# A change to a kernel

A Trainium2 kernel in raw Bass. Each change is traced through the code before it is run; then its result is given, and at the end why.

## The inputs

From the reference program:

~~~python
kernel_name = 'mk_adj_preln_d4_adj_r2_be23f4'
~~~

The reference program's inputs, by name, type and shape:

~~~text
x: float32 [16, 512, 384]
adj: bool [16, 512, 512]
L0_gnn_W: float32 [12, 384, 32]
L0_gnn_b: float32 [32]
L0_gnn_w_src: float32 [12, 32, 1]
L0_gnn_w_dst: float32 [12, 32, 1]
L0_gnn_H_w: float32 [384, 384]
L0_gnn_H_b: float32 [384]
L1_gnn_Wq: float32 [384, 384]
L1_gnn_bq: float32 [384]
L1_gnn_Wk: float32 [384, 384]
L1_gnn_bk: float32 [384]
L1_gnn_Wv: float32 [384, 384]
L1_gnn_bv: float32 [384]
L1_gnn_Wf: float32 [384, 384]
L1_gnn_bf: float32 [384]
L2_gnn_W: float32 [12, 384, 32]
L2_gnn_b: float32 [32]
L2_gnn_w_src: float32 [12, 32, 1]
L2_gnn_w_dst: float32 [12, 32, 1]
L2_gnn_H_w: float32 [384, 384]
L2_gnn_H_b: float32 [384]
L3_gnn_W: float32 [12, 384, 32]
L3_gnn_b: float32 [32]
L3_gnn_w_src: float32 [12, 32, 1]
L3_gnn_w_dst: float32 [12, 32, 1]
L3_gnn_H_w: float32 [384, 384]
L3_gnn_H_b: float32 [384]
~~~

## The kernel

This version passes the check below. Parts that the changes do not touch are left out, as marked.

~~~python
from contextlib import ExitStack
import concourse.bass as bass
from concourse import mybir
F32 = mybir.dt.float32
F32R = mybir.dt.float32r
BF16 = mybir.dt.bfloat16
U8 = mybir.dt.uint8
ALU = mybir.AluOpType
ACT = mybir.ActivationFunctionType
AX_X = mybir.AxisListType.X
P = 128
B = 16
N = 512
D = 384
NT = N // P
KC = D // P
H = 12
E = D // H
PAIRS = H // 2
MH = 6
MD = D // MH
EPS = 1e-5
NEG = -9000000000000000.0
Q0, Q1, Q2, Q3 = 0, 32, 64, 96
TASKS = 17
T_HNT, T_H = 0, 3
T_HT = (7, 9, 10)
T_Z = (8, 13, 14, 16)
T_D, T_S, T_COL = 11, 12, 15
SLOT_TASKS = ((0, 1, 2), (3, 4), (5, 6), (7, 8, 9, 10), (11, 12, 13), (14, 15, 16))
HC = P // E
ROWS = Q3
UNITS = MH * NT
MPAIRS = MH // 2
MTASKS = (("hT", 0), ("hT", 1), ("hT", 2), ("q", 0), ("v", 0), ("k", 0), ("v", 1), ("q", 1), ("v", 2),
          ("k", 1), ("v", 3), ("q", 2), ("k", 2))
MT = len(MTASKS)
SPLIT = tuple(n for n, (kind, c) in enumerate(MTASKS) if kind in "qk")
TASK_AT = {10: 0, 11: 1, 12: 2, 13: 3, 14: 4, 16: 5, 17: 6, 19: 7, 21: 8, 22: 9}
LATE_AT = {0: 10, 1: 11, 3: 12}
M_FIRST = 6
AT_STATS = 5
TURN = 3
AT_PV = 9 + TURN
OUT_AT = {6: 0, 7: 1, 8: 2, 10: 3}
CUT = 11
def program(nc, x, adj, adj_t, gat_w, gat_bias, gat_ws, wq, wk, wv, wf, mha_bias, mha_bf, out, passes=("g0", "m", "g2")):
    ctx = ExitStack()
    with ctx:
        def sb(name, shape, dt=F32):
            return ctx.enter_context(nc.sbuf_tensor(name, shape, dt))
        def sem(name):
            return ctx.enter_context(nc.semaphore(name))
        xin = sb("xin", [P, 2, NT, D])
        hn = sb("hn", [P, NT, D])
        hnT = sb("hnT", [P, KC, N])
        hn1 = sb("hn1", [P, NT, D])
        skip = sb("skip", [P, 2, NT, D])
        with nc.sbuf_tensor("gate", [P, 2, NT, D], F32) as gate:
            pass
        q_parts = sb("q_parts", [P, MH, N], F32R)
        with nc.sbuf_tensor("vals", [P, 2, NT, H, 64], F32) as vals:
            pass
        k_parts = sb("k_parts", [P, 2, MH, N], F32R)
        hb = sb("hb", [P, NT, D])
        thT = sb("thT", [P, KC, N])
        ucol = sb("ucol", [P, 2, NT, H])
        dcol = sb("dcol", [P, NT, H])
        wts = sb("wts", [P, 2, 2, NT, N])
        accT = sb("accT", [P, 2, N])
        rcp = sb("rcp", [P, NT, 2])
        o1 = sb("o1", [P, 2, NT, D])
        ex = sb("ex", [P, NT, D])
        res = sb("res", [P, NT, D])
        rows = sb("rows", [P, N])
        vrow = sb("vrow", [P, N])
        vparts = sb("vparts", [P, 2, N], F32R)
        maskb = sb("maskb", [P, 2, NT, N], U8)
        wcat = sb("wcat", [P, KC, 2 * D])
        wcol = sb("wcol", [P, KC, 2])
        wsd = sb("wsd", [P, KC, 2, 32])
        wts_row = wts[0:1, :, :, :, :].rearrange("p r a t n -> p (r a t n)")
        biasf = wts_row[:, 0:6 * D].rearrange("p (k d) -> p k d", k=3)
        biasp = wts_row[:, 6 * D:7 * D].bitcast(BF16).rearrange("p (k d) -> p k d", k=1)
        brow = sb("brow", [P, 2 * D], BF16)
        nb1 = sb("nb1", [P, 1])
        onesb = sb("onesb", [P, P], BF16)
        ident = sb("ident", [P, P])
# ... lines 89 to 114 left out
        banks = [ctx.enter_context(nc.psum_tensor(f"bank{i}", [P, 512], F32))[:, :] for i in range(8)]
# ... lines 116 to 141 left out
        task_done = sem("task_done")
        task_free = sem("task_free")
        dmax_done = sem("dmax_done")
        dmax_scaled = sem("dmax_scaled")
# ... lines 146 to 192 left out
        def nodes(ap):
            return ap.rearrange("(t p) d -> p t d", p=P)
        def met(eng):
            eng.sem_inc(waits_met[eng.engine], 1)
        def first_graphs_stored(eng, graphs, n):
            if not isinstance(graphs, int) or graphs > 0:
                eng.wait_ge(stored, (graphs - B + n) * 16 + 1)
        def walk(eng, gat, mha):
            n = 0
            if "g0" in passes:
                gat(0, 0, x, 0)
                n += B
            if "m" in passes:
                mha(out if n else x, n)
                n += B
            if "g2" in passes:
                with eng.Fori(0, 2) as l:
                    gat(l * B + B, l + 1, out, n - B)
# ... lines 211 to 226 left out
        def gat_slots(eng, base, pre, slot, drain):
# ... lines 228 to 230 left out
            with eng.Fori(0, B // 2 - 1) as j:
                for s in range(2):
                    i = base + j * 2 + s
                    for p in range(3, PAIRS):
                        slot(i, s, p, True, 2)
                    for p in range(3):
                        slot(i + 1, 1 - s, p, True, 2)
            for p in range(3, PAIRS):
                slot(base + B - 2, 0, p, True, 1)
            for p in range(PAIRS):
                slot(base + B - 1, 1, p, True, 0)
            drain(base + B - 1, 1)
# ... lines 243 to 245 left out
            def load_mask(s, src):
                sp.dma_start(maskb[:, s], src.rearrange("(t p) n -> p t n", p=P)).then_inc(mask_in[s], 16)
# ... lines 248 to 251 left out
                def turn(i, k, s, more):
                    if more:
                        sp.wait_ge(skip_ready, i + 1)
                        met(sp)
                        sp.dma_start(xin[:, s], nodes(src[k + 2])).then_inc(x_in[s], 16)
                        sp.wait_ge(wts_ready, i * H + H)
                        met(sp)
                        load_mask(s, adj_t[k + 2])
                    sp.wait_ge(res_ready, i + 2)
                    met(sp)
                    sp.dma_start(nodes(out[k]), res[:, :, :]).then_inc(stored, 16)
# ... lines 263 to 273 left out
                def turn(i, s, more):
                    if more:
                        sp.wait_ge(m_hn_ready, i + 1)
                        met(sp)
                        sp.dma_start(xin[:, s], nodes(src[i + 2])).then_inc(x_in[s], 16)
                        sp.wait_ge(m_negm_ready, i + 1)
                        met(sp)
                        load_mask(s, adj[i + 2])
                    sp.wait_ge(m_out_read, i * NT + NT + 1)
                    met(sp)
                    sp.dma_start(nodes(out[i]), res[:, :, :]).then_inc(stored, 16)
                def next_x(i):
                    sp.wait_ge(stored, (i + before) * 16 + 17)
                    met(sp)
                    sp.dma_start(res[:, :, :], nodes(src[i + 1])).then_inc(m_x_in, 16)
# ... lines 289 to 299 left out
        def _(pe):
# ... lines 301 to 304 left out
            def task(i, s, k):
                bank = ring[(s * TASKS + k) % 2]
                if not (isinstance(i, int) and i == 0 and k < 2):
                    pe.wait_ge(task_free, i * TASKS + k - 1)
                if k < T_H:
                    if k == 0:
                        pe.wait_ge(hn_ready, i + 1)
                    for t in range(NT):
                        last = nc.tensor.transpose(bank[:, t * P:(t + 1) * P], hn[:, t, k * P:(k + 1) * P], ident[:, :])
                elif k < T_HT[0] or k in T_Z:
                    is_h = k < T_HT[0]
                    t = k - T_H if is_h else T_Z.index(k)
                    cols = slice(0, D) if is_h else slice(D, 2 * D)
                    if k == T_H:
                        pe.wait_ge(task_free, i * TASKS + T_H)
                    nc.tensor.matmul(bank[:, 0:D], onesb[:, :], brow[:, cols], start=True, stop=False)
                    for c in range(KC):
                        last = nc.tensor.matmul(bank[:, 0:D], hnT[:, c, t * P:(t + 1) * P], wcat[:, c, cols],
                                                start=False, stop=c == KC - 1)
                elif k in T_HT:
                    c = T_HT.index(k)
                    if c == 0:
                        pe.wait_ge(task_free, i * TASKS + k)
                    for t in range(NT):
                        last = nc.tensor.transpose(bank[:, t * P:(t + 1) * P], hb[:, t, c * P:(c + 1) * P], ident[:, :])
                elif k in (T_D, T_S):
                    if k == T_D:
                        pe.wait_ge(task_free, i * TASKS + k)
                    for c in range(KC):
                        last = nc.tensor.matmul(bank[32 * c:32 * c + 32, :], wsd[:, c, int(k == T_D), :], thT[:, c, :],
                                                start=True, stop=True, tile_position=(0, 32 * c))
                else:
                    pe.wait_ge(task_free, i * TASKS + T_D + 1)
                    for t in range(NT):
                        last = nc.tensor.transpose(bank[:, t * P:(t + 1) * P], rows[:, t * P:(t + 1) * P], ident[:, :])
                last.then_inc(task_done, 1)
            def broadcast_v(i, s, a):
                if a == 0:
                    pe.wait_ge(vlo_ready, i + 1)
                if not (isinstance(i, int) and i == 0 and a < 4):
                    pe.wait_ge(wts_ready, i * H + a - 3)
                nc.tensor.matmul(vbc[a % 4][:, :], sel[:, a, :], vparts[:, s, :], start=True, stop=True).then_inc(vbc_done, 1)
            def weighted_sums(i, s, p):
                pe.wait_ge(vals_ready, i + 1)
                pe.wait_ge(wts_ready, i * H + 2 * p + 2)
                if not (isinstance(i, int) and i == 0 and p < 1):
                    pe.wait_ge(acc_free, i * PAIRS + p + 1)
                for t in range(NT):
                    for a in range(2):
                        last = nc.tensor.matmul(acc[64 * a:64 * a + 64, :], vals[:, s, t, 2 * p + a, :],
                                                wts[:, p % 2, a, t, :], start=t == 0, stop=t == NT - 1,
                                                tile_position=(0, 64 * a))
                last.then_inc(acc_done, 1)
            def turn_back(i, p):
                pe.wait_ge(acc_free, i * PAIRS + p + 2)
                if not (isinstance(i, int) and i == 0 and p < 1):
                    pe.wait_ge(o1_ready, i * PAIRS + p + 1)
                for t in range(NT):
                    last = nc.tensor.transpose(back[:, t * P:(t + 1) * P], accT[:, p % 2, t * P:(t + 1) * P], ident[:, :])
                last.then_inc(back_done, 1)
            def gat(base, layer, src, off):
                def pre(i, s):
                    for k in range(TASKS):
                        if k == T_H:
                            pe.wait_ge(w_in, 64 * (layer + 1))
                            pe.wait_ge(bias_done, layer + 1)
                        if k == T_D:
                            pe.wait_ge(wprep_pool, layer + 1)
                            pe.wait_ge(sel_ready, 1)
                        task(i, s, k)
                    broadcast_v(i, s, 0)
                    broadcast_v(i, s, 1)
                def slot(i, s, p, prev, nxt):
                    if p >= 1:
                        weighted_sums(i, s, p - 1)
                    elif prev:
                        weighted_sums(i - 1, 1 - s, PAIRS - 1)
                    if p < PAIRS - 1:
                        broadcast_v(i, s, 2 * p + 2)
                        broadcast_v(i, s, 2 * p + 3)
                    for n, k in enumerate(SLOT_TASKS[p]):
                        if nxt:
                            task(i + 1, 1 - s, k)
                        if n == 0 and p >= 1:
                            turn_back(i, p - 1)
                        elif n == 0 and prev:
                            turn_back(i - 1, PAIRS - 1)
                    if p == PAIRS - 1 and nxt:
                        broadcast_v(i + 1, 1 - s, 0)
                        broadcast_v(i + 1, 1 - s, 1)
                def drain(i, s):
                    weighted_sums(i, s, PAIRS - 1)
                    turn_back(i, PAIRS - 1)
                gat_slots(pe, base, pre, slot, drain)
            def mha(src, before):
                def mtask(i, s, n):
                    kind, c = MTASKS[n]
                    bank = mring[n % 2]
                    if not (isinstance(i, int) and i == 0 and n < 2):
                        pe.wait_ge(m_task_free, i * MT + (n - 1 if n >= 2 else 0))
                        if n < 2:
                            pe.wait_ge(m_split, i * len(SPLIT))
                        elif n - 2 in SPLIT:
                            pe.wait_ge(m_split, i * len(SPLIT) + SPLIT.index(n - 2) + 1)
                    if kind == "hT":
                        if c == 0:
                            pe.wait_ge(m_hn_ready, i + 1)
                        for t in range(NT):
                            last = nc.tensor.transpose(bank[:, t * P:(t + 1) * P], hn[:, t, c * P:(c + 1) * P], ident[:, :])
                    elif kind == "v":
                        for k in range(KC):
                            last = nc.tensor.matmul(bank[:, 0:D], hnT[:, k, c * P:(c + 1) * P], mwv[:, k, :],
                                                    start=k == 0, stop=k == KC - 1)
                    else:
                        w = mwq if kind == "q" else mwk
                        if n == SPLIT[0]:
                            pe.wait_ge(m_task_free, i * MT + KC)
                        for k in range(KC):
                            last = nc.tensor.matmul(bank[:, :], w[:, k, c * P:(c + 1) * P], hnT[:, k, :],
                                                    start=k == 0, stop=k == KC - 1)
                    last.then_inc(m_task_done, 1)
                def score(i, u):
                    h, t = u // NT, u % NT
                    if u % 8 == 0:
                        pe.wait_ge(m_split, i * len(SPLIT) + 2 * (h // 2) + 2)
                        pe.wait_ge(m_k_doubled, i * MPAIRS + h // 2 + 1)
                    if not (isinstance(i, int) and i == 0 and u < 2):
                        pe.wait_ge(m_masked, i * UNITS + u - 1)
                    for part in range(2):
                        last = nc.tensor.matmul(s_ps[u % 2][:, :], q_parts[:, h, t * P:(t + 1) * P], k_parts[:, part, h, :],
                                                start=part == 0, stop=part == 1)
                    last.then_inc(m_score_done, 1)
                def turn_probs(i, u):
                    pe.wait_ge(m_prob_ready, i * UNITS + u + 1)
                    if not (isinstance(i, int) and i == 0 and u < 2):
                        pe.wait_ge(m_probT_ready, i * UNITS + u - 1)
                    for k in range(NT):
                        last = nc.tensor.transpose(pt_ps[u % 2][:, k * P:(k + 1) * P], probs[:, u % 3, k * P:(k + 1) * P], ident[:, :])
                    last.then_inc(m_turned, 1)
                def context(i, s, q):
                    pe.wait_ge(m_probT_ready, i * UNITS + 8 * q + 8)
                    if q == 0:
                        pe.wait_ge(m_task_free, i * MT + MTASKS.index(("v", NT - 1)) + 1)
                    pe.wait_ge(m_ctx_ready, i * MPAIRS + q + 1)
                    for k in range(NT):
                        for a in range(2):
                            h = 2 * q + a
                            last = nc.tensor.matmul(ctx_ps[64 * a:64 * a + 64, :], mv_tile[:, s, k, h * MD:(h + 1) * MD],
                                                    probT[:, (s + q) % 2, a, k, :], start=k == 0, stop=k == NT - 1,
                                                    tile_position=(0, 64 * a))
                    last.then_inc(m_pv_done, 1)
                def project(i, t):
                    if t == 0:
                        pe.wait_ge(m_bias_done, 1)
                        pe.wait_ge(m_ctx_ready, i * MPAIRS + MPAIRS + 1)
                    pe.wait_ge(m_out_read, i * NT + t + 1)
                    nc.tensor.matmul(out_ps[:, 0:D], onesb[:, :], brow[:, 0:D], start=True, stop=False)
                    for c in range(KC):
                        last = nc.tensor.matmul(out_ps[:, 0:D], ctxT[:, c, t * P:(t + 1) * P], mwf[:, c, :],
                                                start=False, stop=c == KC - 1)
                    last.then_inc(m_out_done, 1)
                def pre(i, s):
                    for n in range(M_FIRST):
                        if n == SPLIT[0]:
                            pe.wait_ge(m_scaled, 1)
                        mtask(i, s, n)
                    score(i, 0)
                def at(i, s, u, prev, nxt):
                    if u < UNITS - 1:
                        score(i, u + 1)
                    elif nxt:
                        score(i + 1, 0)
                    if nxt and u in TASK_AT:
                        mtask(i + 1, 1 - s, TASK_AT[u])
                    if prev and u in LATE_AT:
# ... lines 480 to 492 left out
                def drain(i, s):
                    for u in range(UNITS - TURN, UNITS):
                        turn_probs(i, u)
                    context(i, s, 2)
                    for t in range(NT):
                        project(i, t)
# ... lines 499 to 501 left out
        def _(act):
            act.sem_inc(acc_free, 1)
            act.sem_inc(m_ctx_ready, 1)
            def load_first_graph(src, graphs, gat_graphs):
                if not isinstance(gat_graphs, int) or gat_graphs > 0:
                    act.wait_ge(skip_ready, gat_graphs)
                first_graphs_stored(act, graphs, 2)
                met(act)
                act.dma_start(xin[:, 0], nodes(src[0])).then_inc(x_in[0], 16)
            def load_second_graph(src):
                act.dma_start(xin[:, 1], nodes(src[1])).then_inc(x_in[1], 16)
            def normalize(i, s):
                act.wait_ge(nmr_ready, i + 1)
                act.wait_ge(hn_used, i) if not (isinstance(i, int) and i == 0) else None
                for t in range(NT):
                    last = nc.scalar.activation(hn[:, t, :], xin[:, s, t, :], ACT.Relu, bias=nmr[:, t:t + 1], scale=rstd[:, t:t + 1])
                last.then_inc(hn_ready, 1)
            def empty(i, s, k):
                bank = ring[(s * TASKS + k) % 2]
                act.wait_ge(task_done, i * TASKS + k + 1)
                if k < T_H:
                    last = nc.scalar.activation(hnT[:, k, :], bank[:, :], ACT.Copy)
                elif k < T_HT[0]:
                    if k == T_H and not (isinstance(i, int) and i == 0):
                        act.wait_ge(vals_ready, i)
                    last = nc.scalar.activation(hb[:, k - T_H, :], bank[:, 0:D], ACT.Copy)
                elif k in T_Z:
                    if k == T_Z[0] and not (isinstance(i, int) and i == 0):
                        act.wait_ge(res_ready, i)
                    last = nc.scalar.activation(gate[:, s, T_Z.index(k), :], bank[:, 0:D], ACT.Tanh, scale=0.5)
                elif k in T_HT:
                    last = nc.scalar.activation(thT[:, T_HT.index(k), :], bank[:, :], ACT.Tanh, bias=nb1[:, :])
                elif k == T_D:
                    act.wait_ge(dmax_ready, i + 1)
                    last = nc.scalar.activation(rows[0:ROWS, :], bank[0:ROWS, :], ACT.Exp, bias=dm[0:ROWS, 1:2],
                                                scale=slope[0:ROWS, 0:1])
                elif k == T_S:
                    last = nc.scalar.activation(vrow[0:ROWS, :], bank[0:ROWS, :], ACT.Relu, bias=dm[0:ROWS, 0:1])
                else:
                    by_head = bank.rearrange("p (t c r) -> p t c r", t=NT, c=4)
                    for tile, r in ((ucol[:, s, :, :], 0), (dcol[:, :, :], HC), (vals[:, s, :, :, E], HC)):
                        last = nc.scalar.activation(tile.rearrange("p t (c r) -> p t c r", c=KC),
                                                    by_head[:, :, 0:KC, r:r + HC], ACT.Copy)
                last.then_inc(task_free, 1)
                if k == T_S:
                    act.wait_ge(task_free, i * TASKS + T_S + 1)
                    nc.scalar.activation(vrow[0:ROWS, :], vrow[0:ROWS, :], ACT.Exp, scale=-0.8).then_inc(rows_ready, 1)
                    act.wait_ge(rows_ready, i + 1)
                    nc.scalar.activation(vparts[0:ROWS, s, :], vrow[0:ROWS, :], ACT.Copy).then_inc(vhi_ready, 1)
            def copy_acc(i, p):
                act.wait_ge(acc_done, i * PAIRS + p + 1)
                if not (isinstance(i, int) and i == 0 and p < 2):
                    act.wait_ge(back_done, i * PAIRS + p)
                nc.scalar.activation(accT[:, p % 2, :], acc[:, :], ACT.Copy).then_inc(acc_free, 1)
            def exps(i, s):
                act.wait_ge(o1_ready, i * PAIRS + PAIRS + 1)
                if not (isinstance(i, int) and i == 0):
                    act.wait_ge(res_ready, i + 1)
                nc.scalar.activation(ex[:, :, :], o1[:, s, :, :], ACT.Exp, bias=minus1[:, :]).then_inc(exp_done, 1)
            def gat(base, layer, src, off):
# ... lines 562 to 566 left out
                def pre(i, s):
                    if isinstance(i, int) and i == 0:
                        act.wait_ge(const_done, 1)
                        nc.scalar.activation(sel[:, :, :], selF, ACT.Copy).then_inc(sel_ready, 1)
                    normalize(i, s)
                    for k in range(TASKS):
                        if k == T_HT[0]:
                            act.wait_ge(bias_done, layer + 1)
                        if k == T_D:
                            normalize(i + 1, 1 - s)
                            act.wait_ge(vals_cleared, layer + 1)
                        empty(i, s, k)
                def slot(i, s, p, prev, nxt):
                    if p == 2 and prev:
                        exps(i - 1, 1 - s)
                    if p >= 1:
                        copy_acc(i, p - 1)
                    elif prev:
                        copy_acc(i - 1, PAIRS - 1)
                    if nxt:
                        for k in SLOT_TASKS[p]:
                            empty(i + 1, 1 - s, k)
                    if nxt == 2 and p == 5:
                        normalize(i + 2, s)
                def drain(i, s):
                    copy_acc(i, PAIRS - 1)
                    exps(i, s)
                gat_slots(act, base, pre, slot, drain)
            def mha(src, before):
# ... lines 596 to 602 left out
                def normalize(i, s, tiles=range(NT)):
                    act.wait_ge(m_nmr_ready, i + 1)
                    for t in tiles:
                        last = nc.scalar.activation(hn[:, t, :], xin[:, s, t, :], ACT.Relu, bias=nmr[:, t:t + 1], scale=rstd[:, t:t + 1])
                    if tiles[-1] == NT - 1:
                        last.then_inc(m_hn_ready, 1)
# ... lines 609 to 627 left out
                def double_low(i, n):
                    c = MTASKS[n][1]
                    act.wait_ge(m_split, i * len(SPLIT) + SPLIT.index(n) + 1)
                    for a in range(2):
                        own, other = slice(64 * a, 64 * a + 64), slice(64 * (1 - a), 64 * (1 - a) + 64)
                        last = nc.scalar.activation(k_parts[other, 1, 2 * c + a, :],
                                                    k_parts[own, 1, 2 * c + a, :].bitcast(F32), ACT.Copy)
                    last.then_inc(m_k_doubled, 1)
                def exp(i, u):
                    act.wait_ge(m_masked, i * UNITS + u + 1)
                    if not (isinstance(i, int) and i == 0 and u < 3):
                        act.wait_ge(m_prob_ready, i * UNITS + u - 2)
                    r = u % 3
                    nc.scalar.activation(expd[:, r, :], scores[:, r, :], ACT.Exp, bias=nmax[:, r:r + 1], scale=-1.0,
                                         accum_out=rsum[:, r:r + 1]).then_inc(m_exp_done, 1)
                def copy_ctx(i, q):
                    act.wait_ge(m_pv_done, i * MPAIRS + q + 2)
                    if q == 0:
                        act.wait_ge(m_out_done, i * NT + 1)
                    nc.scalar.activation(ctxT[:, q, :], ctx_ps[:, :], ACT.Identity, bias=mbias[:, 2, q:q + 1]).then_inc(m_ctx_ready, 1)
                def pre(i, s):
                    normalize(i, s)
                    for n in range(M_FIRST):
                        if n == SPLIT[0]:
                            act.wait_ge(m_scaled, 1)
                        empty(i, s, n)
                        if MTASKS[n][0] == "k":
                            double_low(i, n)
                def at(i, s, u, prev, nxt):
                    exp(i, u)
                    for due, n in tuple(TASK_AT.items()) + tuple(LATE_AT.items()):
                        if MTASKS[n][0] != "k" or (due + 3) % UNITS != u:
                            continue
                        if n in TASK_AT.values() and due + 3 < UNITS:
                            if nxt:
                                double_low(i + 1, n)
                        elif prev:
                            double_low(i, n)
                    if not prev and u >= 3 and M_FIRST + u - 3 < MT and MTASKS[M_FIRST + u - 3][0] == "k":
                        double_low(i, M_FIRST + u - 3)
                    if nxt and u == AT_STATS + 2:
                        normalize(i + 1, 1 - s, range(2))
                    if nxt and u == AT_STATS + 3:
                        normalize(i + 1, 1 - s, range(2, NT))
                    if nxt and u in TASK_AT:
                        empty(i + 1, 1 - s, TASK_AT[u])
                    if prev and u in LATE_AT:
# ... lines 675 to 684 left out
        def _(dve):
# ... lines 686 to 697 left out
                nc.vector.memset(slope[q:q + HC, :], 0.8)
                nc.vector.memset(low[q:q + 2 * HC, :], -1.0)
            for q in (Q0, Q1):
                nc.vector.memset(onesb[q:q + 1, :], 1.0)
            nc.vector.memset(onesb[Q2:Q2 + 1, :], 1.0).then_inc(const_step, 1)
            dve.wait_ge(const_step, 2)
            for q in (Q0, Q1, Q2):
                last = nc.vector.memset(low[q:q + HC, :], 0.0)
            last.then_inc(const_step, 1)
            def ln_stats(s, loads, n, stats_done, aggr_done, var_done):
                dve.wait_ge(x_in[s], loads)
                for t in range(NT):
                    last = nc.vector.bn_stats(st6[:, t, :], xin[:, s, t, :])
                last.then_inc(stats_done, 1)
                dve.wait_ge(stats_done, n)
                met(dve)
                for t in range(NT):
                    last = nc.vector.bn_aggr(mv[:, t, :], st6[:, t, :])
                last.then_inc(aggr_done, 1)
                dve.wait_ge(aggr_done, n)
                nc.vector.tensor_scalar(veps[:, :], mv[:, :, 1], EPS, None, ALU.add).then_inc(var_done, 1)
            def bias_rows(layer):
                n = [layer * 6]
                def link(ins):
                    n[0] = n[0] + 1
                    ins.then_inc(bias_step, 1)
                    dve.wait_ge(bias_step, n[0])
                dve.wait_ge(w_in, 64 * (layer + 1))
                nc.vector.tensor_scalar(nb1[:, :], nb1[:, :], -1.0, -1.0, ALU.mult, ALU.add)
                link(nc.vector.tensor_scalar(biasf[:, 0, 0:D], biasf[:, 0, 0:D], 1.0, None, ALU.add))
                link(nc.vector.tensor_copy(brow[0:1, :], biasf[:, 0, :]))
                link(nc.vector.tensor_tensor(biasf[:, 1, :], biasf[:, 0, :], brow[0:1, :], ALU.subtract))
                link(nc.vector.tensor_copy(biasp[:, 0, :], biasf[:, 1, :]))
                link(nc.vector.tensor_tensor(biasf[:, 2, :], biasf[:, 1, :], biasp[:, 0, :], ALU.subtract))
                link(nc.vector.tensor_copy(brow[Q1:Q1 + 1, :], biasp[:, 0, :]))
                nc.vector.tensor_copy(brow[Q2:Q2 + 1, :], biasf[:, 2, :]).then_inc(bias_done, 1)
            def neg_mean(i):
                dve.wait_ge(rstd_ready, i + 1)
                nc.vector.scalar_tensor_tensor(out=nmr[:, :], in0=mv[:, :, 0], scalar=-1.0, in1=rstd[:, :],
                                               op0=ALU.mult, op1=ALU.mult).then_inc(nmr_ready, 1)
            def dmax(i, s):
                d_bank = ring[(s * TASKS + T_D) % 2]
                dve.wait_ge(task_done, i * TASKS + T_D + 1)
                nc.vector.tensor_reduce(dm[0:ROWS, 0:1], d_bank[0:ROWS, :], AX_X, ALU.max).then_inc(dmax_done, 1)
                dve.wait_ge(dmax_done, i + 1)
                nc.vector.scalar_tensor_tensor(out=dm[0:ROWS, 1:2], in0=dm[0:ROWS, 0:1], scalar=-1.0, in1=slope[0:ROWS, :],
                                               op0=ALU.mult, op1=ALU.mult).then_inc(dmax_ready, 1)
            def v_low(i, s):
                dve.wait_ge(vhi_ready, i + 1)
                nc.vector.scalar_tensor_tensor(out=vparts[0:ROWS, s, :], in0=vparts[0:ROWS, s, :].bitcast(F32),
                                               scalar=low[0:ROWS, :], in1=vrow[0:ROWS, :],
                                               op0=ALU.mult, op1=ALU.add).then_inc(vlo_ready, 1)
            def values(i, s):
                dve.wait_ge(task_free, i * TASKS + T_COL + 1)
                nc.vector.tensor_tensor(vals[:, s, :, :, 0:E], hb[:, :, :].rearrange("p t (a e) -> p t a e", e=E),
                                        dcol[:, :, :].unsqueeze(3).to_broadcast([P, NT, H, E]),
                                        ALU.mult).then_inc(vals_ready, 1)
            def weights(i, s, a):
                dve.wait_ge(vbc_done, i * H + a + 1)
                if a % 2 == 0 and not (isinstance(i, int) and i == 0 and a < 4):
                    dve.wait_ge(acc_done, i * PAIRS + a // 2 - 1)
                for t in range(NT):
                    last = nc.vector.scalar_tensor_tensor(out=wts[:, a // 2 % 2, a % 2, t, :], in0=vbc[a % 4][:, :],
                                                          scalar=ucol[:, s, t, a:a + 1], in1=maskb[:, s, t, :],
                                                          op0=ALU.max, op1=ALU.mult)
                last.then_inc(wts_ready, 1)
            def divide(i, s, p):
                g = i * PAIRS + p + 1
                b4 = back.rearrange("p (t a c) -> p t a c", t=NT, a=2)
                dve.wait_ge(back_done, g + 1)
                nc.vector.reciprocal(rcp[:, :, :], b4[:, :, :, E]).then_inc(rcp_done, 1)
                dve.wait_ge(rcp_done, g)
                nc.vector.tensor_tensor(o1[:, s, :, 2 * p * E:(2 * p + 2) * E].rearrange("p t (a e) -> p t a e", e=E),
                                        b4[:, :, :, 0:E], rcp[:, :, :].unsqueeze(3).to_broadcast([P, NT, 2, E]),
                                        ALU.mult).then_inc(o1_ready, 1)
            def finish(i, s, off):
                dve.wait_ge(exp_done, i + 1)
                nc.vector.scalar_tensor_tensor(out=ex[:, :, :], in0=ex[:, :, :], scalar=1.0, in1=o1[:, s, :, :],
                                               op0=ALU.min, op1=ALU.max).then_inc(elu_done, 1)
                dve.wait_ge(elu_done, i + 1)
                dve.wait_ge(skip_ready, i + 1)
                nc.vector.tensor_tensor(ex[:, :, :], ex[:, :, :], gate[:, s, :, :], ALU.mult).then_inc(gated, 1)
                dve.wait_ge(gated, i + 1)
                dve.wait_ge(stored, (i + off) * 16 + 1)
                nc.vector.tensor_tensor(res[:, :, :], ex[:, :, :], skip[:, s, :, :], ALU.add).then_inc(res_ready, 1)
            def gat(base, layer, src, off):
                def nth(i, s):
                    return 8 * (i + off - s) + 16
                def pre(i, s):
                    stats(i, s)
                    neg_mean(i)
                    bias_rows(layer)
                    stats(i + 1, 1 - s)
                    neg_mean(i + 1)
                    dve.wait_ge(mask_in[s], nth(i, s))
                    dmax(i, s)
                    v_low(i, s)
                    values(i, s)
                def stats(i, s):
                    ln_stats(s, nth(i, s), i + 1, bn_stats_done, bn_aggr_done, var_ready)
                def slot(i, s, p, prev, nxt):
                    if p == 0 and prev:
                        dve.wait_ge(mask_in[s], nth(i, s))
                    weights(i, s, 2 * p)
                    if p >= 2:
                        divide(i, s, p - 2)
                    elif prev:
                        divide(i - 1, 1 - s, PAIRS + p - 2)
                    if p == 4 and nxt == 2:
                        stats(i + 2, s)
                    if p == 5 and nxt == 2:
                        neg_mean(i + 2)
                    if p == 5 and nxt:
                        v_low(i + 1, 1 - s)
                    weights(i, s, 2 * p + 1)
                    if p == 4 and nxt:
                        dmax(i + 1, 1 - s)
                    if p == 2 and prev:
                        finish(i - 1, 1 - s, off)
                    if p == 5 and nxt:
                        values(i + 1, 1 - s)
                def drain(i, s):
                    divide(i, s, PAIRS - 2)
                    divide(i, s, PAIRS - 1)
                    finish(i, s, off)
                gat_slots(dve, base, pre, slot, drain)
            def mha(src, before):
                def prepare_weights():
                    made = [0]
                    def link(ins):
                        made[0] += 1
                        ins.then_inc(m_bias_step, 1)
                        dve.wait_ge(m_bias_step, made[0])
                    dve.wait_ge(m_w_in, 16 * 5)
                    nc.vector.tensor_scalar(mwq, mwq, 0.125, None, ALU.mult)
                    nc.vector.tensor_scalar(mbias[:, 0, :], mbias[:, 0, :], 0.125, None, ALU.mult).then_inc(m_scaled, 1)
                    dve.wait_ge(m_bf_in, 16)
                    link(nc.vector.tensor_copy(brow[0:1, 0:D], biasf[:, 0, 0:D]))
                    link(nc.vector.tensor_tensor(biasf[:, 1, 0:D], biasf[:, 0, 0:D], brow[0:1, 0:D], ALU.subtract))
                    link(nc.vector.tensor_copy(biasp[:, 0, 0:D], biasf[:, 1, 0:D]))
                    link(nc.vector.tensor_tensor(biasf[:, 2, 0:D], biasf[:, 1, 0:D], biasp[:, 0, 0:D], ALU.subtract))
                    link(nc.vector.tensor_copy(brow[Q1:Q1 + 1, 0:D], biasp[:, 0, 0:D]))
                    nc.vector.tensor_copy(brow[Q2:Q2 + 1, 0:D], biasf[:, 2, 0:D]).then_inc(m_bias_done, 1)
                def stats(i, s):
                    ln_stats(s, 8 * (i + before - s) + 16, i + 1, m_stats_done, m_aggr_done, m_var_ready)
                def neg_mean(i):
                    dve.wait_ge(m_rstd_ready, i + 1)
                    nc.vector.scalar_tensor_tensor(out=nmr[:, :], in0=mv[:, :, 0], scalar=-1.0, in1=rstd[:, :],
                                                   op0=ALU.mult, op1=ALU.mult).then_inc(m_nmr_ready, 1)
                def split(i, n):
                    kind, c = MTASKS[n]
                    bank = mring[n % 2]
                    dve.wait_ge(m_task_free, i * MT + n + 1)
                    for a in range(2):
                        own, other = slice(64 * a, 64 * a + 64), slice(64 * (1 - a), 64 * (1 - a) + 64)
                        if kind == "q":
                            last = nc.vector.scalar_tensor_tensor(out=q_parts[other, 2 * c + a, :], in0=bank[own, :],
                                                                  scalar=mbias[own, 0, c:c + 1],
                                                                  in1=q_parts[own, 2 * c + a, :].bitcast(F32),
                                                                  op0=ALU.add, op1=ALU.subtract)
                        else:
                            last = nc.vector.scalar_tensor_tensor(out=k_parts[own, 1, 2 * c + a, :], in0=bank[own, :],
                                                                  scalar=mbias[own, 1, c:c + 1],
                                                                  in1=k_parts[own, 0, 2 * c + a, :].bitcast(F32),
                                                                  op0=ALU.add, op1=ALU.subtract)
                    last.then_inc(m_split, 1)
                def masked(i, s, u):
                    if u == 0:
                        dve.wait_ge(m_negm_ready, i + 1)
                    dve.wait_ge(m_score_done, i * UNITS + u + 1)
                    if not (isinstance(i, int) and i == 0 and u < 3):
                        dve.wait_ge(m_exp_done, i * UNITS + u - 2)
                    met(dve)
                    r = u % 3
                    nc.vector.tensor_tensor_reduce(out=scores[:, r, :], in0=s_ps[u % 2][:, :], in1=negm[:, s, u % NT, :],
                                                   scale=-1.0, scalar=3e38, op0=ALU.add, op1=ALU.min,
                                                   accum_out=nmax[:, r:r + 1]).then_inc(m_masked, 1)
                def invert(i, u):
                    dve.wait_ge(m_exp_done, i * UNITS + u + 1)
                    if not (isinstance(i, int) and i == 0 and u < 3):
                        dve.wait_ge(m_prob_ready, i * UNITS + u - 2)
                    nc.vector.reciprocal(rinv[:, u % 3:u % 3 + 1], rsum[:, u % 3:u % 3 + 1]).then_inc(m_rinv_ready, 1)
                def copy_probT(i, s, u):
                    h, t = u // NT, u % NT
                    q = h // 2
                    dve.wait_ge(m_turned, i * UNITS + u + 1)
                    if u % 8 == 0 and not (isinstance(i, int) and i == 0 and q < 2):
                        dve.wait_ge(m_pv_done, i * MPAIRS + q)
                    nc.vector.tensor_copy(probT[:, (s + q) % 2, h % 2, :, t * P:(t + 1) * P],
                                          pt_ps[u % 2].rearrange("p (k n) -> p k n", k=NT)).then_inc(m_probT_ready, 1)
                def residual(i, t):
                    dve.wait_ge(m_out_done, i * NT + t + 2)
                    if t == 0:
                        dve.wait_ge(m_x_in, i * 16 + 16)
                    nc.vector.tensor_tensor(res[:, t, :], out_ps[:, 0:D], res[:, t, :], ALU.add).then_inc(m_out_read, 1)
                def pre(i, s):
                    stats(i, s)
                    neg_mean(i)
                    prepare_weights()
                    for n in SPLIT:
                        if n < M_FIRST:
                            split(i, n)
                def at(i, s, u, prev, nxt):
                    masked(i, s, u)
                    if u >= 1:
# ... lines 903 to 909 left out
                    if prev and u in OUT_AT:
                        residual(i - 1, OUT_AT[u])
                    if nxt and TASK_AT.get(u - 2) in SPLIT:
                        split(i + 1, TASK_AT[u - 2])
                    if prev and TASK_AT.get(u - 2 + UNITS) in SPLIT:
# ... lines 915 to 917 left out
                    if not prev and M_FIRST + u - 2 in SPLIT and u >= 2:
                        split(i, M_FIRST + u - 2)
                    if nxt and u == AT_STATS:
                        stats(i + 1, 1 - s)
                    if nxt and u == AT_STATS + 1:
                        neg_mean(i + 1)
                def drain(i, s):
                    invert(i, UNITS - 1)
                    for u in range(UNITS - TURN - 1, UNITS):
                        copy_probT(i, s, u)
                    for t in range(NT):
                        residual(i, t)
                mha_units(dve, pre, at, drain)
            walk(dve, gat, mha)
        @block.gpsimd
        def _(pool):
            made = [0]
            def link(ins):
                made[0] += 1
                ins.then_inc(pool_const, 1)
                pool.wait_ge(pool_const, made[0])
            link(nc.gpsimd.memset(ident[:, :], 0.0))
            link(nc.gpsimd.memset(selF, 0.0))
            link(nc.gpsimd.memset(wsd[:, :, :], 0.0))
            link(nc.gpsimd.memset(mhalf[:, :], -0.5))
            link(nc.gpsimd.affine_select(out=ident[:, :], in_=ident[:, :], compare_op=ALU.not_equal, fill=1.0,
                                         base=0, pattern=[[-1, P]], channel_multiplier=1))
            for first in (0, HC):
                by_row = selF.rearrange("p (c r) n -> p c r n", c=KC)
                link(nc.gpsimd.affine_select(out=by_row, in_=by_row, compare_op=ALU.not_equal, fill=1.0, base=-first,
                                             pattern=[[-32, KC], [-1, HC], [0, P]], channel_multiplier=1))
            pool.wait_ge(const_step, 3)
            pool.sem_inc(const_done, 1)
            def rsqrt(i):
                pool.wait_ge(var_ready, i + 1)
                nc.gpsimd.tensor_tensor(rstd[:, :], veps[:, :], mhalf[:, :], ALU.pow).then_inc(rstd_ready, 1)
            def skip_early(i, s):
                pool.wait_ge(hn_ready, i + 1)
                if not (isinstance(i, int) and i == 0):
                    pool.wait_ge(res_ready, i)
                nc.gpsimd.tensor_tensor(skip[:, s, :, :], xin[:, s, :, :], hn[:, :, :], ALU.add).then_inc(xh_done, 1)
                if not (isinstance(i, int) and i == 0):
                    pool.wait_ge(skip_ready, i)
                    met(pool)
                nc.gpsimd.tensor_scalar(hn1[:, :, :], hn[:, :, :], 1.0, 1.0, ALU.add, ALU.mult).then_inc(hn_used, 1)
            def skip_late(i, s):
                pool.wait_ge(task_free, i * TASKS + T_Z[-1] + 1)
                pool.wait_ge(hn_used, i + 1)
                met(pool)
                nc.gpsimd.tensor_scalar(gate[:, s, :, :], gate[:, s, :, :], 0.5, 0.5, ALU.mult, ALU.add).then_inc(gate_half, 1)
                pool.wait_ge(gate_half, i + 1)
                nc.gpsimd.tensor_tensor(hn1[:, :, :], hn1[:, :, :], gate[:, s, :, :], ALU.mult).then_inc(gate_prod, 1)
                pool.wait_ge(gate_prod, i + 1)
                pool.wait_ge(xh_done, i + 1)
                nc.gpsimd.tensor_tensor(skip[:, s, :, :], skip[:, s, :, :], hn1[:, :, :], ALU.subtract).then_inc(skip_ready, 1)
            def gat(base, layer, src, off):
                def pre(i, s):
                    rsqrt(i)
                    pool.wait_ge(rstd_ready, i + 1)
                    pool.wait_ge(w_in, 64 * (layer + 1))
                    met(pool)
                    for j in range(HC):
                        own = slice(E * j, E * j + E)
                        for first in (0, HC):
                            last = nc.gpsimd.tensor_copy(wsd[own, :, :, first + j], wcol[own, :, :])
                    last.then_inc(wprep_pool, 1)
                    pool.wait_ge(wprep_pool, layer + 1)
                    pool.wait_ge(hn_ready, i + 1)
                    rsqrt(i + 1)
                    skip_early(i, s)
                    nc.gpsimd.memset(vals[:, :, :, :, :], 0.0).then_inc(vals_cleared, 1)
                def slot(i, s, p, prev, nxt):
                    if p == 4 and nxt == 2:
                        rsqrt(i + 2)
                    if p == 0:
                        skip_late(i, s)
                    if p == 1 and nxt:
                        skip_early(i + 1, 1 - s)
                gat_slots(pool, base, pre, slot, lambda i, s: None)
            def mha(src, before):
                def rsqrt(i):
                    pool.wait_ge(m_var_ready, i + 1)
                    nc.gpsimd.tensor_tensor(rstd[:, :], veps[:, :], mhalf[:, :], ALU.pow).then_inc(m_rstd_ready, 1)
                def mask(i, s):
                    pool.wait_ge(mask_in[s], 8 * (i + before - s) + 16)
                    met(pool)
                    nc.gpsimd.tensor_scalar(negm[:, s, :, :], maskb[:, s, :, :], -1.0, -NEG, ALU.add, ALU.mult).then_inc(m_negm_ready, 1)
                def scale(i, u):
                    r = u % 3
                    pool.wait_ge(m_rinv_ready, i * UNITS + u + 1)
                    if not (isinstance(i, int) and i == 0 and u < 3):
                        pool.wait_ge(m_turned, i * UNITS + u - 2)
                    met(pool)
                    nc.gpsimd.tensor_scalar(probs[:, r, :], expd[:, r, :], rinv[:, r:r + 1], 1.0, ALU.mult, ALU.mult).then_inc(m_prob_ready, 1)
                def pre(i, s):
                    rsqrt(i)
                    mask(i, s)
                def at(i, s, u, prev, nxt):
                    if u >= 1:
                        scale(i, u - 1)
                    elif prev:
                        scale(i - 1, UNITS - 1)
                    if nxt and u == AT_STATS:
                        rsqrt(i + 1)
                    if nxt and u == AT_PV + 1:
                        mask(i + 1, 1 - s)
                mha_units(pool, pre, at, lambda i, s: scale(i, UNITS - 1))
            walk(pool, gat, mha)
def layout(inputs):
    import numpy as np
    def a(name):
        return np.asarray(inputs[name])
    gat = ("L0_gnn_", "L2_gnn_", "L3_gnn_")
    adj = a("adj")
    return {
        "x": np.ascontiguousarray(a("x")),
        "adj": np.ascontiguousarray(adj),
        "adj_t": np.ascontiguousarray(adj.transpose(0, 2, 1)),
        "gat_w": np.stack([np.concatenate([a(g + "W").transpose(1, 0, 2).reshape(D, D), a(g + "H_w").T], 1) for g in gat]),
        "gat_bias": np.stack([np.concatenate([np.tile(a(g + "b"), H), a(g + "H_b")])[None] for g in gat]),
        "gat_ws": np.stack([np.stack([a(g + "w_src").reshape(D), a(g + "w_dst").reshape(D)], 1) for g in gat]),
        "wq": a("L1_gnn_Wq"), "wk": a("L1_gnn_Wk"), "wv": a("L1_gnn_Wv"), "wf": a("L1_gnn_Wf"),
        "mha_bias": np.ascontiguousarray(np.stack([a("L1_gnn_" + n) for n in ("bq", "bk", "bv")]).reshape(3, KC, P).transpose(2, 0, 1)),
        "mha_bf": a("L1_gnn_bf")[None],
    }
def kernel(**inputs):
    import numpy as np
    import concourse.bacc as bacc
    from concourse import mybir as mb
    from concourse.bass_utils import run_bass_kernel_spmd
    arrays = layout(inputs)
    nc = bacc.Bacc("TRN2", target_bir_lowering=False, num_devices=1)
    aps = [nc.dram_tensor(n, v.shape, mb.dt.from_np(v.dtype), kind="ExternalInput").ap() for n, v in arrays.items()]
    out = nc.dram_tensor("out", (B, N, D), mb.dt.float32, kind="ExternalOutput").ap()
    program(nc, *aps, out)
    r = run_bass_kernel_spmd(nc, [arrays], core_ids=[0])
    return np.asarray(r.results[0]["out"])
~~~

## The check

Each version is built for the chip and then run in the instruction-level simulator with its race detector on. The run must end, and the outputs must be finite and agree with the reference within bounds. A version can fail by a data race, a semaphore race, a deadlock, NaN or inf, wrong values, a read of memory that it has not written, or a refusal by the build. The simulator fills memory that was never written with NaN and refuses most reads of bytes that still belong to an earlier tile.

## Change 1, to the kernel above

~~~diff
--- before.py
+++ after.py
@@ -25,8 +25,8 @@
 TASKS = 17
 T_HNT, T_H = 0, 3
 T_HT = (7, 9, 10)
-T_Z = (8, 13, 14, 16)
-T_D, T_S, T_COL = 11, 12, 15
+T_Z = (8, 12, 14, 16)
+T_D, T_S, T_COL = 11, 13, 15
 SLOT_TASKS = ((0, 1, 2), (3, 4), (5, 6), (7, 8, 9, 10), (11, 12, 13), (14, 15, 16))
 HC = P // E
 ROWS = Q3
@@ -385,13 +385,13 @@
                     for n, k in enumerate(SLOT_TASKS[p]):
                         if nxt:
                             task(i + 1, 1 - s, k)
+                        if n == 0 and p == PAIRS - 1 and nxt:
+                            broadcast_v(i + 1, 1 - s, 0)
+                            broadcast_v(i + 1, 1 - s, 1)
                         if n == 0 and p >= 1:
                             turn_back(i, p - 1)
                         elif n == 0 and prev:
                             turn_back(i - 1, PAIRS - 1)
-                    if p == PAIRS - 1 and nxt:
-                        broadcast_v(i + 1, 1 - s, 0)
-                        broadcast_v(i + 1, 1 - s, 1)
                 def drain(i, s):
                     weighted_sums(i, s, PAIRS - 1)
                     turn_back(i, PAIRS - 1)
@@ -799,13 +799,15 @@
                     if p == 0 and prev:
                         dve.wait_ge(mask_in[s], nth(i, s))
                     weights(i, s, 2 * p)
+                    if p == 0 and prev:
+                        values(i, s)
                     if p >= 2:
                         divide(i, s, p - 2)
                     elif prev:
                         divide(i - 1, 1 - s, PAIRS + p - 2)
+                    if p == 3 and nxt == 2:
+                        stats(i + 2, s)
                     if p == 4 and nxt == 2:
-                        stats(i + 2, s)
-                    if p == 5 and nxt == 2:
                         neg_mean(i + 2)
                     if p == 5 and nxt:
                         v_low(i + 1, 1 - s)
@@ -814,8 +816,6 @@
                         dmax(i + 1, 1 - s)
                     if p == 2 and prev:
                         finish(i - 1, 1 - s, off)
-                    if p == 5 and nxt:
-                        values(i + 1, 1 - s)
                 def drain(i, s):
                     divide(i, s, PAIRS - 2)
                     divide(i, s, PAIRS - 1)
@@ -987,7 +987,7 @@
                     skip_early(i, s)
                     nc.gpsimd.memset(vals[:, :, :, :, :], 0.0).then_inc(vals_cleared, 1)
                 def slot(i, s, p, prev, nxt):
-                    if p == 4 and nxt == 2:
+                    if p == 3 and nxt == 2:
                         rsqrt(i + 2)
                     if p == 0:
                         skip_late(i, s)
~~~

### Trace

1. The hunks.
 - Constants: `T_Z = (8, 12, 14, 16)` and `T_S = 13`. The second gate task and the source-score task swap places in slot 4. This touches the ring banks, `gate`, `vrow` and `vparts`.
 - PE `slot`: the two `broadcast_v(i + 1, 1 - s, 0/1)` of slot 5 move from after task 16 to just after task 14, ahead of `turn_back(i, 4)`. They touch `vbc[0]`, `vbc[1]` and `vlo_ready`.
 - DVE `slot`: `values` moves from the end of slot 5 of graph i-1 to slot 0 of graph i, after `weights(i, 0)`. `stats(i + 2)` moves from slot 4 to slot 3, and `neg_mean(i + 2)` from slot 5 to slot 4.
 - DVE `slot`: the old `values(i + 1, 1 - s)` is deleted.
 - Pool `slot`: `rsqrt(i + 2)` moves from slot 4 to slot 3.

2. Swap, banks. `bank = ring[(s * TASKS + k) % 2]`. For s=0, T_D=11 uses ring[1], task 12 ring[0] and task 13 ring[1]. T_S therefore now shares T_D's bank, which DVE `dmax` also reads. Can task 13 overwrite it early? Its wait is `task_free >= i*17 + 12`, meaning tasks 0 to 11 are emptied. Emptying T_D begins with `act.wait_ge(dmax_ready, i + 1)`, and that fires after the reduce. Both readers of the bank are finished. Task 12 waits for i*17+11, so task 10 is out of ring[0]. For s=1 the parities flip together and `dmax` computes its own index from `T_D`.

3. Swap, operands. Task 12 takes the `k in T_Z` branch with t = 1 and needs `hnT`, `wcat` and `brow`, all waited for at `T_H`. Task 13 needs `thT`; the wait at T_D, `task_free >= i*17 + 11`, covers tasks 7, 9 and 10. T_COL reads `rows`, which T_D's emptying writes: its wait is `T_D + 1` = 12. In `pre`, the `wprep_pool` wait still sits at k == 11, ahead of both.

4. Swap, ACT side. `empty(13)` waits for `task_free >= i*17 + 14`, its own increment, before the in-place Exp. Is `vrow` still being read by `v_low` of the previous graph? ACT has already passed T_D of this graph, whose `dmax_ready` comes from a `dmax` later on DVE than that `v_low`. The Vector queue is strict FIFO by the Trainium skill's PSUM page, and the semaphore fires on the producing instruction. `dm[:, 0:1]` stays until the next graph's `dmax`, which needs task 11 of that graph, well beyond 13. The gate's first wait is still at `T_Z[0]` = 8 and `skip_late` still waits for task 16.

5. Broadcast move: could PE now block on `vlo_ready` while DVE needs something PE has yet to issue? In slot 5 of graph i, DVE runs `weights(i, 10)`, `divide(i, 3)`, `v_low(i+1)`, `weights(i, 11)`.
 - `weights(i, 10)` needs `vbc_done >= i*12 + 11`. Broadcasts 10 and 11 are PE slot 4. Its `acc_done >= i*6 + 4` is also met by slot 4.
 - `divide(i, 3)` needs `turn_back(i, 3)`, issued in PE slot 4 after task 11.
 - `v_low(i+1)` needs `vhi_ready`, from ACT's empty of task 13, also slot 4.
 None needs `turn_back(i, 4)` or tasks 15 and 16. ACT's slot 5 starts with `copy_acc(i, 4)`, fed by `weighted_sums(i, 4)`, which precedes the broadcasts. No cycle forms.

6. Broadcast banks. For a=0 the wait is `wts_ready >= (i+1)*12 - 3 = i*12 + 9`, so `weights(i, 8)` has left `vbc[0]`. For a=1 it is i*12+10, so `weights(i, 9)` has left `vbc[1]`. `vparts[:, 1 - s]` is complete through `vlo_ready >= i + 2`.

7. `values` move, count first. The base graph keeps its call in `pre`. Lines 228 to 230 of `gat_slots` are left out. The printed loop gives `slot(i + 1, 1 - s, p, True, 2)` for p=0 on graphs base+1 to base+14. The tail gives p=0 with `prev` True on base+15. That is 15 calls plus one, so 16 per layer, provided the unseen base slots carry a false `prev`, as `divide(i - 1, ...)` and `finish(i - 1, ...)` under `prev` require.

8. `values`, inputs and consumers. It waits for `task_free >= i*17 + 16`, so T_COL of graph i is emptied. Could `hb` or `dcol` be overwritten by graph i+1 first, now that the read is later? ACT's `empty(i+1, 3)` in slot 1 does `act.wait_ge(vals_ready, i + 1)`, that is, `values(i)`. Tasks 3 to 6 and the `dcol` write at 15 follow it in ACT order. Does that wait deadlock? DVE reaches `values(i)` after `weights(i, 0)` alone, whose broadcast was issued in slot 5 of graph i-1. `weighted_sums(i, 0)` runs in PE slot 1 and waits for `vals_ready >= i + 1`.

9. `values`, the output. `vals[:, s]` was last read by `weighted_sums(i-2, 5)`. The preceding `weights(i, 0)` waits for `acc_done >= i*6 - 1`, which covers pair 4 of graph i-1 and everything before it. DVE slot 0 then runs `divide(i-1, 4)`, whose `turn_back(i-1, 4)` was issued in PE slot 5. PE's `weighted_sums(i-1, 5)` needs `weights(i-1, 11)`, also earlier. The delay creates no loop.

10. `stats(i + 2)` in slot 3: is its x load reachable? SP's `turn(i)` waits for `skip_ready >= i + 1`, from Pool's `skip_late(i)` in slot 0. Before that, `turn(i-1)` must pass `res_ready >= i + 1`, from `finish(i-1)`, DVE slot 2. Slot 2 precedes slot 3, so the DMA can be issued. That margin is a single slot, but it holds. For base+0 no earlier turn of the layer stands in front.

11. LN chain hazards. `stats` overwrites `veps`; Pool's `rsqrt(i+1)` read it before `rstd_ready`, which `neg_mean(i+1)` awaited. `mv` was read by that same earlier DVE instruction. Now Pool: `rsqrt(i+2)` in slot 3 overwrites `rstd`, read by `normalize(i+1)` on ACT. Is that ordered? Pool's slot 1 ran `skip_early(i+1)`, whose first line waits for `hn_ready >= i + 2`, so the normalisation is over. In the first graph, `normalize(base+1)` sits in ACT `pre` and the same slot 1 covers it. `neg_mean(i+2)` writes `nmr` after `rstd_ready >= i + 3`, hence after the same point.

12. Can Pool and DVE block each other? `skip_early(i+1)` waits for `res_ready >= i + 1`, which is `finish(i-1)` in DVE slot 2. `neg_mean(i+2)` is slot 4 and needs Pool's slot 3, which needs DVE's slot 3. All waits point backwards. `dmax(i+1)` at the end of slot 4 comes after `neg_mean` but depends on PE task 11 only. Counts: `nxt == 2` at p=3, 4 and 5 occurs for base to base+13, so all three calls match in number, and `normalize(i + 2)` in ACT slot 5 follows.

13. Weighing. No step left an unordered access, an unwritten read or a circular wait. The arithmetic is the same work in another order, with the same operands and no new instruction form. The riskiest new access is the later read of `hb` and `dcol` in `values(i)`, closed by `act.wait_ge(vals_ready, i)` at `T_H`. Next is the earlier `rstd` overwrite, closed by `pool.wait_ge(hn_ready, i + 1)` in `skip_early`. The version is expected to pass; the small remaining doubt lies in the left-out lines.

Verdict before the run: it passes the check (chance of passing: 92 in 100).

### Result

The version read memory that it had not written, or went out of bounds.

~~~text
RuntimeError: Attempt to read data for sbuf tensor ucol (id: 17) accessed memory that's uninitialized
~~~

## Trying a fix

The message reports a read of unwritten `ucol`. Only the emptying of T_COL, task 15, writes it. `weights(i, s, 0)` reads `ucol[:, s, t, 0:1]` but waits only for `vbc_done` and `acc_done`. Its cover was `values`, which waited for `task_free >= i * TASKS + 16` at the end of the previous slot 5. The change puts `values(i, s)` after `weights`, and moves the broadcast ahead of task 15, so the weights can start early. Graph 0 keeps `values` in `pre`; graph 1 is the first to read the unwritten half `ucol[:, 1]`. Later graphs would read stale columns. The repair must supply the T_COL wait before `weights(i, s, 0)`. Placing it beside the mask wait keeps both moves; later weights follow it on the same engine.

~~~diff
--- before.py
+++ after.py
@@ -799,4 +799,5 @@
                     if p == 0 and prev:
                         dve.wait_ge(mask_in[s], nth(i, s))
+                        dve.wait_ge(task_free, i * TASKS + T_COL + 1)
                     weights(i, s, 2 * p)
                     if p == 0 and prev:
~~~

The new wait orders all three copies of T_COL before the first weights of each graph with `prev`. It cannot close a cycle: task 15 and its emptying belong to the previous slot 5, and need `divide(i - 1, 3)`, `weights(i - 1, 9)` and, through the broadcast now ahead of task 15, `v_low(i)`, all earlier on DVE. No semaphore count changes. The remaining risk is a second fault in the moved statistics or in left-out lines, which the early stop may have hidden; it looks small. Chance of passing: 90 in 100.

The patched version passed the check.

The run confirms that the added wait suffices in the simulator; the patched version was not run on a chip. The patch cures the fault and keeps every move of the change. It gives up the overlap of `weights(i, s, 0)` with the emptying of T_COL, and makes the same wait inside that later `values` redundant. The wait could also stand in `weights` for `a == 0`.

## Why change 1 failed

The deciding rule comes from the code's waits together with the message: a read of what another engine wrote is ordered only by a wait that implies its writer's completion. Before the change, the wait inside `values` held the in-order Vector queue and so protected the weights behind it.

The fault could also show on a chip: the Trainium skill's architecture page says engines synchronize only through semaphores, so stale scalars could be read.

The trace in hindsight. What steps 8 and 9 state holds, but they are incomplete: they treat `values` only as a producer of `vals` and a reader of `hb` and `dcol`. Step 8 says "DVE reaches `values(i)` after `weights(i, 0)` alone" and uses this only to rule out a deadlock; what `weights(i, 0)` itself reads is not asked.

The wait inside `values` was assumed to serve `values` alone. The T_COL branch of `empty`, for which it waits, fills `ucol`, `dcol` and a column of `vals` under one increment. Listing the waits that left with the deleted `values(i + 1, 1 - s)` would have exposed the uncovered read.

Step 6 examined the moved broadcasts for bank reuse and `vparts` only. It missed that `vbc_done` can now rise before task 15 is even issued. The claim in step 13 that no unordered access and no unwritten read remains is therefore false, and so is its ranking of the later read of `hb` and `dcol` as the riskiest new access: the uncovered read of `ucol` is, and it stands in printed lines. The recounted semaphore values in steps 2, 5 and 9 hold, and so does the count of calls in step 7.

To carry over. When a block that contains a semaphore wait moves later on an in-order queue, check every instruction it used to precede for data that only that wait covered, including other tensors filled under the same increment.
